# A change to a kernel

A Trainium2 kernel in raw Bass. Each change is traced through the code before it is run; then its result is given, and at the end why.

## The inputs

From the reference program:

~~~python
kernel_name = 'mk_xattn_ffn_d2_seqx_r4_e7d21c'
~~~

The reference program's inputs, by name, type and shape:

~~~text
x: float32 [4, 1024, 256]
ctx_1024: float32 [4, 154, 256]
mask_Bx1x1xS2_ik0: int32 [4, 1, 1, 154]
L0_xattn_W: float32 [256, 512]
L0_xattn_b: float32 [256]
L0_ffn_Wg: float32 [8, 256]
L0_ffn_W1: float32 [8, 512, 256]
L0_ffn_W2: float32 [8, 256, 512]
L0_ffn_W3: float32 [8, 512, 256]
L1_xattn_W_out: float32 [256, 256]
L1_ffn_w_gate: float32 [768, 256]
L1_ffn_w_up: float32 [768, 256]
L1_ffn_w_down: float32 [256, 768]
~~~

## The kernel

This version passes the check below. Parts that the changes do not touch are left out, as marked.

~~~python
from contextlib import ExitStack
import numpy as np
import concourse.bass as bass
from concourse import mybir
F32 = mybir.dt.float32
F32R = mybir.dt.float32r
BF16 = mybir.dt.bfloat16
F16 = mybir.dt.float16
I32 = mybir.dt.int32
U32 = mybir.dt.uint32
I16 = mybir.dt.int16
U16 = mybir.dt.uint16
# ... lines 13 to 15 left out
P = 128
B, L, D = 4, 1024, 256
# ... lines 18 to 20 left out
DC = D // P
S2 = 154
SR = S2 - P
E, CAP, H = 8, 512, 512
HC = H // P
CT = CAP // P
# ... lines 27 to 31 left out
DIGITS = 15
QB = 32
EPS = 1e-5
STEP = 4
# ... lines 36 to 45 left out
C_ID, C_ONE, C_BLK, C_TRI = 0, P, 2 * P, 3 * P
C_IND = 4 * P
C_END = C_IND + E
# ... lines 49 to 91 left out
class Chain:
    def __init__(self, eng, sem):
        self.eng, self.sem, self.n = eng, sem, 0
    def step(self, ins):
        ins.then_inc(self.sem, 1)
        self.n += 1
    def wait(self):
        self.eng.wait_ge(self.sem, self.n)
# ... lines 100 to 167 left out
def build(nc, a, out):
    with ExitStack() as ctx:
        def sem(name):
            return ctx.enter_context(nc.semaphore(name))
        def sb(stack, name, shape, dt=F32):
            return stack.enter_context(nc.sbuf_tensor(name, shape, dt))
        bank = [ctx.enter_context(nc.psum_tensor(f"bank{i}", [P, 1024], F32)) for i in range(4)]
# ... lines 175 to 181 left out
        cst = sb(ctx, "cst", [P, C_END])
        ident = cst[:, C_ID:C_ID + P]
        ones = cst[:, C_ONE:C_ONE + P]
# ... lines 185 to 190 left out
        idx = sb(ctx, "idx", [P, E, CT], U32)
# ... lines 192 to 206 left out
        k_in, k_set, k_kb, k_hi, k_lo, w_in = (sem("key_" + n) for n in "in set kb hi lo w".split())
        g_mask, g_mk = sem("g_mask"), sem("g_mk")
# ... lines 209 to 226 left out
        def key_remainders(dve, raw, K, Kr, b, h):
            rows = slice(h * SW + 32, h * SW + 48)
            dve.wait_ge(k_hi, NKH * b + 3 * h + 3)
            dve.scalar_tensor_tensor(K[rows, :, h, :], raw[0][rows, :, 0:P], any16[rows, b:b + 1], K[rows, :, h, :].bitcast(F32),
                                     ALU.mult, ALU.subtract).then_inc(k_lo, 1)
            for o in range(2):
                dve.scalar_tensor_tensor(key_tail(Kr, rows, h, o), raw_tail(raw[0], rows, o), any16[rows, b:b + 1],
                                         key_tail(Kr, rows, h, o).bitcast(F32), ALU.mult, ALU.subtract).then_inc(k_lo, 1)
        x1 = sb(resid, "x1", [P, NT, D])
        WE = DC * H
        e0 = ctx.enter_context(ExitStack())
        wh0, wl0 = sb(e0, "wh0", [P, 3, WE], F32R), sb(e0, "wl0", [P, 3, WE], F32R)
        xg1 = sb(e0, "xg1", [P, CT, ROW])
# ... lines 240 to 243 left out
        sg = sb(l0, "sg", [P, 2 * P])
        shift = sb(l0, "shift", [P, NT])
        grid = sb(l0, "grid", [P, G_END])
        x1_out = sem("x1_out")
        with ExitStack() as st:
            RING = 4
# ... lines 250 to 254 left out
            summed = wh0[:].rearrange("p m w -> p (m w)")[:, 0:B * DC * S2].rearrange("p (b c s) -> p b c s", b=B, c=DC)
            xT = [sb(st, f"xT{i}", [P, STEP, DC, P]) for i in range(RING)]
# ... lines 257 to 266 left out
            x_in = [sem(f"x_in{n}") for n in range(B + 1)]
            xT_in = [sem(f"xT_in{i}") for i in range(RING)]
            id_in, w1_in, ctx0_in, ctx_in, w2_in, rest_in = (sem(n + "_in") for n in "id w1 ctx0 ctx w2 rest".split())
            s_dve, s_once, s_sums, s_copy, s_bias, s_csum, s_xb = (sem("s_" + n) for n in "dve once sums copy bias csum xb".split())
            s_x, s_var, s_root, s_mm, s_x1, s_st, s_t2, s_x1T, s_sc = (
                sem("s_" + n) for n in "x var root mm x1 st t2 x1T sc".split())
# ... lines 273 to 276 left out
            with nc.Block() as block:
                @block.sync
                def _(sp):
# ... lines 280 to 282 left out
                    def turned_rows(s):
                        if s >= RING:
                            sp.wait_ge(s_mm, 2 * (s - RING) + 2)
                        sp.dma_start(xT[s % RING][:], a["xT"][s]).then_inc(xT_in[s % RING], 16)
# ... lines 287 to 290 left out
                    sp.dma_start(cst[:, 0:2 * P], a["cst"][:, 0:2 * P]).then_inc(id_in, 16)
# ... lines 292 to 310 left out
                    sp.dma_start(cst[:, 2 * P:C_END], a["cst"][:, 2 * P:C_END]).then_inc(rest_in, 16)
# ... lines 312 to 316 left out
                def _(act):
# ... lines 318 to 322 left out
                    act.dma_start(xT[0][:], a["xT"][0]).then_inc(xT_in[0], 16)
# ... lines 324 to 329 left out
                    def context_sum(b):
                        for c in range(DC):
                            act.activation(summed[:, b, c, :], ctxT[:, b, c, :], ACT.Copy, accum_out=csum[:, b, c:c + 1]).then_inc(s_csum, 1)
                    def x1_turned(s):
# ... lines 334 to 336 left out
                        act.copy(x1T[s % RING][:].rearrange("p k c t -> p (k c t)"), bank[1 - s % 2][:, :]).then_inc(s_x1T, 1)
# ... lines 338 to 354 left out
                    act.copy(raw_sg[:], dots).then_inc(s_copy, 1)
                @block.vector
                def _(dve):
# ... lines 358 to 363 left out
                    def spreads(b):
                        t = slice(b * BT, (b + 1) * BT)
                        dve.wait_ge(s_x, (b + 1) * BT)
                        ch.step(dve.tensor_tensor(tmp[:, t], stats[:, t, 1], stats[:, t, 4], ALU.subtract))
# ... lines 368 to 404 left out
                    def masks_any():
# ... lines 406 to 410 left out
                        cm.step(dve.tensor_tensor(bic[:], bic[:], anyv[:].unsqueeze(2).broadcast_to([P, B, 2]), ALU.subtract))
                        cm.step(dve.tensor_scalar(anyb[:], anyv[:], sel[:, 1:2], None, ALU.mult))
                    def masks_rest():
# ... lines 414 to 416 left out
                        for b in range(B):
                            cm.step(dve.tensor_scalar(kbm[:, b, :], kbm[:, b, :], anyb[:, b:b + 1], None, ALU.subtract))
                        cm.step(dve.tensor_copy(identb[:], ident))
                        cm.step(dve.tensor_copy(identr[:], ident))
# ... lines 421 to 495 left out
                    ch.link(dve.tensor_tensor(sg[:], bank[2][:, 0:2 * P], raw_sg[:], ALU.mult))
# ... lines 497 to 517 left out
                def _(pe):
                    def times_w1(u):
# ... lines 520 to 523 left out
                        for k in range(UT):
                            for c in range(DC):
                                mm = pe.matmul(product[u % 3][:, k * D:(k + 1) * D], xT[s % RING][:, u % 2 * UT + k, c, :], wx1T[:, c, :],
                                               start=(c == 0), stop=(c == DC - 1))
                        mm.then_inc(s_mm, 1)
                    def x1_turn(s):
# ... lines 530 to 532 left out
                        for k in range(STEP):
                            for c in range(DC):
                                mm = pe.transpose(bank[1 - s % 2][:, (k * DC + c) * P:(k * DC + c + 1) * P],
                                                  x1[:, s * STEP + k, c * P:(c + 1) * P], ident)
# ... lines 537 to 579 left out
                    for k in range(2):
                        mm = pe.transpose(bank[2][:, k * P:(k + 1) * P], rx[:, k, :], ident)
                    mm.then_inc(s_sums, 1)
        NW = 2 * HIC * D + DC * HI
        wn = x1[:].rearrange("p t d -> p (t d)")[:, 0:NW]
        wblk = wn.rearrange("p (n q) -> p n q", q=QB)
        f_w, f_dve = sem("f_w"), sem("f_dve")
        flat = xr[:].rearrange("p t d -> p (t d)")
        w = [flat[:, i * 3 * WE:(i + 1) * 3 * WE].rearrange("p (m w) -> p m w", m=3) for i in range(2)]
        h = flat[:, 6 * WE:6 * WE + HC * CAP].rearrange("p (c t) -> p c t", c=HC)
# ... lines 590 to 597 stand in the diff
                                        bass.IndirectOffsetOnAxis(ap=idx[:, e, k:k + 1], axis=0)).then_inc(e_got[e % 2], 16)
        def expert_weights(eng, e, i):
            for m, name in enumerate(("w1T", "w3T", "w2T")):
                eng.dma_start(w[i][:, m, :].rearrange("p (c h) -> p c h", c=HC if m == 2 else DC),
                              a[name][bass.ds(e, 1)].rearrange("o (c p) h -> p (o c) h", p=P)).then_inc(e_w[i], 16)
        with ExitStack() as st:
            above = [sb(st, f"above{j}", [P, 2 * P]) for j in range(3)]
# ... lines 605 to 611 stand in the diff
            gt, eq, cgt, ceq = (sb(st, n, [P, 2 * P]) for n in ("gt", "eq", "cgt", "ceq"))
# ... lines 613 to 619 stand in the diff
            token = sb(st, "token", [P, CELLS, 4], F16)
            high_mark, low_mark = sb(st, "high_mark", [P, 32, 4], I16), sb(st, "low_mark", [P, 16, 4], I16)
            hot_hi = sb(st, "hot_hi", [P, CELLS, 32, 4], F16)
            hot = sb(st, "hot", [P, CELLS, 16, 4], F16)
# ... lines 624 to 630 stand in the diff
            UNIT = [float(1 << max(29 - 2 * n, 0)) for n in range(DIGITS + 1)]
# ... lines 632 to 638 stand in the diff
                    expert_weights(sp, i, i)
                for s in range(NS):
                    sp.wait_ge(d_row, s * STEP + STEP)
                    sp.dma_start(tiles(row_dram)[:, s * STEP:(s + 1) * STEP, 0:D], xn[s % 2][:]).then_inc(d_put[s % 2], 16)
                sp.wait_ge(x1_out, 16 * B)
                at = 0
                for name, n, cols in (("w_up", HIC, D), ("w_gate", HIC, D), ("w_down", DC, HI)):
                    sp.dma_start(wn[:, at:at + n * cols].rearrange("p (n w) -> p n w", n=n),
                                  a[name].rearrange("(n p) w -> p n w", p=P)).then_inc(f_w, 16)
                    at += n * cols
                sp.wait_ge(d_act, 4)
# ... lines 650 to 656 stand in the diff
                ch.step(dve.tensor_scalar(v[:], sg[:], half, 2.0, ALU.mult, ALU.mult))
                ch.step(dve.tensor_scalar(want, half, float(2 * CAP - N - 1), 0.5 * (N + 1), ALU.mult, ALU.add))
                tot.step(dve.tensor_copy(cand[:], grid[:, 0:3]))
                ch.step(dve.memset(found[:], 0.0))
                ch.wait()
                def tested(n, tests):
                    tot.wait()
                    for j in range(tests):
                        dve.tensor_scalar(above[j][:], v[:], cand[:, j:j + 1].bitcast(F32), 0.0, ALU.is_ge, ALU.add,
                                          accum_out=cnt3[:, j:j + 1]).then_inc(d_cnt, 1)
                def counted(n, tests):
                    dve.wait_ge(d_pe, n + 2)
                    tot.link(dve.tensor_scalar(got[:, 0:tests], bank[1][:, 0:tests], want, 0.0, ALU.is_ge, ALU.add, accum_out=cnt))
                def maxima(n):
                    if n == 1:
                        dve.wait_ge(d_sum, MAXES)
                        dve.tensor_reduce(emax[:], bank[2][0:1, 0:P].rearrange("o (u e) -> o e u", e=E), AX.X,
                                          ALU.max).then_inc(d_mid, 1)
                    if n == 2:
                        dve.wait_ge(d_sum, MAXROW)
                        dve.scalar_tensor_tensor(junk[:, 0:E], bank[2][:, 512:512 + E], -1.0, cst[:, C_IND:C_IND + E],
                                                 ALU.mult, ALU.mult, accum_out=negmax).then_inc(d_mid, 1)
                for n in range(DIGITS + 1):
                    tests = 3 if n < DIGITS else 1
# ... lines 681 to 683 left out
                    tested(n, tests)
# ... lines 685 to 687 left out
                    counted(n, tests)
                    if n < HIGH - 1:
                        tot.step(dve.scalar_tensor_tensor(cand[:], cnt.broadcast_to([P, 3]), UNIT[n], base[:, n % 2, :], ALU.mult, ALU.add))
                        ch.link(dve.scalar_tensor_tensor(nxt, cnt, UNIT[n], now, ALU.mult, ALU.add))
                    elif n == HIGH - 1:
                        tot.step(dve.scalar_tensor_tensor(thr[:], cnt, UNIT[n], now, ALU.mult, ALU.add))
# ... lines 694 to 696 left out
                    elif n < DIGITS:
                        tot.link(dve.scalar_tensor_tensor(tail[:, 0:wide], cnt.broadcast_to([P, wide]), UNIT[n], base[:, n % 2, 0:wide],
                                                          ALU.mult, ALU.add))
                        tot.step(dve.tensor_tensor(cand[:, 0:wide], tail[:, 0:wide], thr[:].broadcast_to([P, wide]), ALU.bitwise_or))
                        ch.link(dve.scalar_tensor_tensor(nxt, cnt, UNIT[n], now, ALU.mult, ALU.add))
                    else:
                        tot.link(dve.tensor_tensor(tail[:, 0:1], cnt, now, ALU.add))
                        tot.link(dve.tensor_tensor(bits.bitcast(I32), tail[:, 0:1], thr[:], ALU.bitwise_or))
                ch.link(dve.tensor_scalar(star, bits, half, 2.0, ALU.mult, ALU.mult))
                ch.step(dve.tensor_scalar(gt[:], sg[:], star, 0.0, ALU.is_gt, ALU.add, accum_out=sums[:, 0:1]))
                dve.tensor_scalar(eq[:], sg[:], star, 0.0, ALU.is_equal, ALU.add, accum_out=sums[:, 1:2]).then_inc(d_mid, 1)
# ... lines 708 to 711 left out
                dve.wait_ge(d_sum, PRIOR)
                ch.link(dve.tensor_copy(prior[:], bank[3][:, 0:4]))
                ch.step(dve.scalar_tensor_tensor(gone, prior[:, 2:3], -1.0, prior[:, 1:2], ALU.mult, ALU.subtract))
                ch.link(dve.tensor_tensor(before, prior[:, 0:1], prior[:, 1:2], ALU.add))
                ch.link(dve.tensor_scalar(need, gone, float(CAP), None, ALU.add))
                ch.step(dve.scalar_tensor_tensor(pick[:], ceq[:], need, eq[:], ALU.is_le, ALU.mult))
                ch.link(dve.scalar_tensor_tensor(slot[:], ceq[:], need, cgt[:], ALU.min, ALU.add))
                ch.link(dve.tensor_tensor(pick[:], pick[:], gt[:], ALU.add))
                dve.scalar_tensor_tensor(slot[:], slot[:], before, pick[:], ALU.add, ALU.mult).then_inc(d_mid, 1)
                dve.wait_ge(d_act, 1)
                dve.tensor_tensor_reduce(wt[:], ex[:], pick[:], 1.0, 0.0, ALU.mult, ALU.add, accum_out=sume).then_inc(d_mid, 1)
                dve.wait_ge(d_sum, SLOTS)
# ... lines 724 to 730 stand in the diff
                                      low_mark[:].unsqueeze(1).broadcast_to([P, CHUNK, 16, 4]), ALU.is_equal).then_inc(d_hot, 1)
                    dve.tensor_tensor(hot_hi[:, r], hi[:, r].unsqueeze(2).broadcast_to([P, CHUNK, 32, 4]),
                                      high_mark[:].unsqueeze(1).broadcast_to([P, CHUNK, 32, 4]), ALU.is_equal).then_inc(d_hot, 1)
                    dve.wait_ge(d_hot, 3 * c + 1)
                    dve.tensor_tensor(hot_id[:, r], hot[:, r], token[:, r].unsqueeze(2).broadcast_to([P, CHUNK, 16, 4]),
                                      ALU.mult).then_inc(d_hot, 1)
                one_hot(0)
                dve.wait_ge(d_sum, EXPS)
                dve.reciprocal(rsum, bank[1][:, 512:513]).then_inc(d_mid, 1)
                for c in range(1, CELLS // CHUNK):
                    one_hot(c)
                dve.wait_ge(d_sum, IDS)
                dve.tensor_scalar(ids[:], TOK, float(N // 2), None, ALU.add).then_inc(d_mid, 1)
                dve.wait_ge(d_sum, SPREAD)
                dve.tensor_copy(idx[:].rearrange("p (q e) k -> p q e k", q=2),
                                bank[0][:, 512:512 + E * CT].rearrange("p (e q k) -> p q e k", e=4, q=2)).then_inc(d_mid, 1)
            def search_scalar(act):
                act.preload_act_table(ACT.Exp)
                act.wait_ge(d_mid, 3)
                act.activation(ex[:], sg[:], ACT.Exp, bias=negmax).then_inc(d_act, 1)
                act.wait_ge(e_w[0], 48)
                for m in range(3):
                    act.copy(wh0[:, m, :], w[0][:, m, :]).then_inc(e_wh, 1)
                act.wait_ge(d_mid, 7)
                act.activation(wn16[:], wt[:], ACT.Copy, scale=rsum).then_inc(d_act, 1)
                act.wait_ge(d_sum, WTS)
                for k in range(2):
                    act.copy(wT[:].rearrange("p (i g k) e -> p k g i e", k=2, g=4)[:, k],
# ... lines 759 to 764 stand in the diff
                for s in range(NS):
                    if s >= 2:
                        pool.wait_ge(d_put[s % 2], 16 * (s // 2))
                    for k in range(STEP):
# ... lines 769 to 794 stand in the diff
                    if n == 1:
# ... lines 796 to 803 stand in the diff
                pe.matmul(bank[1][:, 512:513], blk, sume, start=True, stop=True).then_inc(d_sum, 1)
                pe.wait_ge(d_act, 2)
                halves(bank[2], wn16)
                for r in range(CELLS):
                    q = r % 2
                    if r % CHUNK == 0:
                        pe.wait_ge(d_hot, 3 * (r // CHUNK) + 3)
                    mm = pe.matmul(bank[3][:, 512 + q * 64:512 + (q + 1) * 64], hot_hi[:, r].rearrange("p h e -> p (h e)"),
                                   hot_id[:, r].rearrange("p l e -> p (l e)"), start=(r == 0), stop=(r >= CELLS - 2), skip_group_check=True)
                mm.then_inc(d_sum, 1)
                pe.wait_ge(d_mid, 8)
                for e in range(4):
                    for g in range(CT):
                        mm = pe.matmul(bank[0][32 * g:32 * g + 32, 512 + 2 * CT * e:512 + 2 * CT * (e + 1)],
# ... lines 818 to 826 stand in the diff
            wi = x1[:].rearrange("p t d -> p (t d)")[:, NW:NW + NW // 2].bitcast(I16)
            QE = NW // QB // E
            wmax, winv = sb(se, "wmax", [P, QE]), sb(se, "winv", [P, QE])
            wh, wl = [wh0, sb(se, "wh1", [P, 3, WE], F32R)], [wl0, sb(se, "wl1", [P, 3, WE], F32R)]
            xh, xl = ([sb(se, f"x{part}{i}", [P, DC, CAP], F32R) for i in range(2)] for part in "hl")
            hh, hl = (sb(se, f"h{part}", [P, HC, CAP], F32R) for part in "hl")
            xg = [xg0, xg1]
            yw = [wdownT[:].rearrange("p c d -> p (c d)")[:, 0:CT * D].rearrange("p (k d) -> p k d", k=CT),
                  sb(se, "yw1", [P, CT, D])]
            gate = [wgateT[:].rearrange("p c n -> p (c n)")[:, i * CAP:(i + 1) * CAP] for i in range(2)]
            se.close()
            e0.close()
            e_free = sem("e_free")
            e_turn = sem("e_turn")
# ... lines 841 to 845 left out
            PUT, YW = 16 * CT * E, 2 * CT + E * CT
# ... lines 847 to 866 left out
            v_in = [sem(f"v_in{i}") for i in range(2)]
            f_in = [sem(f"f_in{s}") for s in range(NQ)]
            f_st, f_norm, f_cp, f_wt, f_rs, f_one = (sem("f_" + n) for n in "st norm cp wt rs one".split())
# ... lines 870 to 874 left out
            ACT_WORK = {"q": ("qt", 1), "c": ("tb", 2), "f": ("at", -1), "o": ("out", 0), "k": ("key", 0), "Q": ("qt", 0), "C": ("tb", 1),
                        "x": ("xt", 0), "W": ("split", 0)}
# ... lines 877 to 903 left out
            full, done = [sem(f"pair_full{i}") for i in range(2)], [sem(f"pair_done{i}") for i in range(2)]
            s_full, p_done, v_done, o_done, t_done, n_rec, n_done = (sem("a_" + n) for n in "s p v o t rec n".split())
            q_q, q_qb, q_qx, q_x3, q_st = (sem("q_" + n) for n in "q qb qx x3 st".split())
# ... lines 907 to 915 left out
            def attention_sync(sp):
                sp.wait_ge(e_yw, YW)
                value_loads(sp, 0)
                sp.dma_start(woT[:], a["woT"].rearrange("(c p) e -> p c e", p=P)).then_inc(w_in, 16)
                sp.wait_ge(e_put, PUT)
# ... lines 921 to 936 left out
            def attention_gpsimd(pool):
                def split(s):
                    pool.wait_ge(q_q, s * QT + QT)
                    if s:
                        wait_full(pool, "qt", s - 1, QT - 1)
                    pool.tensor_copy(qx[:, :, :, 0:HD], q[:]).then_inc(q_qx, 1)
                    pool.tensor_copy(qx[:, :, :, 2 * HD:3 * HD], q[:]).then_inc(q_qx, 1)
                    pool.wait_ge(q_qx, s * 3 + 1)
                    pool.tensor_tensor(qx[:, :, :, HD:2 * HD], q[:], qx[:, :, :, 0:HD].bitcast(F32), ALU.subtract).then_inc(q_qx, 1)
                pool.wait_ge(e_yw, YW)
# ... lines 947 to 951 left out
                split(0)
                split(1)
                for s in range(NQ):
                    if s + 2 < NQ:
                        split(s + 2)
            def attention_vector(dve):
# ... lines 958 to 974 left out
                def queries(s):
                    if s:
                        wait_full(dve, "tb", s - 1, 0)
                    for k in range(QT):
                        t = s * QT + k
                        dve.tensor_scalar(qb[:, k, :, 0:HD], xr[:, t, :].rearrange("p (h d) -> p h d", d=HD),
                                          mean[:, t:t + 1], rstd[:, t:t + 1], ALU.subtract, ALU.mult).then_inc(q_qb, 1)
                    if s:
                        dve.wait_ge(q_qx, s * 3)
                    for k in range(QT):
                        t = s * QT + k
                        dve.tensor_scalar(q[:, k, :, :], xr[:, t, :].rearrange("p (h d) -> p h d", d=HD),
                                          mean[:, t:t + 1], rstd[:, t:t + 1], ALU.subtract, ALU.mult).then_inc(q_q, 1)
# ... lines 988 to 1024 left out
                def normal(s):
                    dve.wait_ge(f_in[s], 32)
                    for t in range(s * QT, (s + 1) * QT):
                        dve.tensor_scalar(xr[:, t, :], xr[:, t, :], mean[:, t:t + 1], rstd[:, t:t + 1],
                                          ALU.subtract, ALU.mult).then_inc(h_xn, 1)
# ... lines 1030 to 1066 left out
            def attention_scalar(act):
# ... lines 1068 to 1075 left out
                def cast(s):
                    if s < NQ:
# ... lines 1078 to 1081 left out
                        act.copy(qTb[:].rearrange("p k g t -> p (k g t)"), pair[i][:].bitcast(BF16)).then_inc(done[i], 1)
                def turned(s, f):
                    if s < NQ:
                        i, n = TURN["qt", s, f]
                        act.wait_ge(full[i], n + 1)
                        if s >= 2:
                            act.wait_ge(s_full, (s - 1) * UNITS)
                        act.copy(qT[s % 2][:, 2 * f:2 * f + 2, :, :].rearrange("p n k t -> p (n k t)"), pair[i][:]).then_inc(done[i], 1)
                def outputs(n):
                    if 0 <= n < NQ * G:
# ... lines 1092 to 1094 left out
                        act.copy(ob[n % 2], O_[n % 2]).then_inc(o_done, 1)
                def features(s):
                    if s >= 0:
# ... lines 1098 to 1101 left out
                        act.copy(attT.rearrange("p c t -> p (c t)"), pair[i][:]).then_inc(done[i], 1)
                def normal_turned(b):
                    i, n = TURN["xt", b, 0]
                    act.wait_ge(full[i], n + 1)
                    act.copy(xnT[:, b, :], pair[i][:]).then_inc(done[i], 1)
                for i, wT in enumerate((wupT, wgateT)):
                    for c in range(DC):
                        act.wait_ge(f_wt, i * DC + c + 1)
                        act.copy(wT[:, c, :], bank[i * DC + c][:, 0:HI]).then_inc(f_cp, 1)
                for g in range(2):
                    act.wait_ge(f_wt, 2 * DC + g + 1)
                    act.wait_ge(e_put, PUT - 16 * CT)
                    act.copy(wdownT[:, g * 3:g * 3 + 3, :], bank[g][:, 0:3 * D].rearrange("p (c d) -> p c d", c=3)).then_inc(f_cp, 1)
                def filler(kind, s):
# ... lines 1116 to 1118 left out
                    if kind == "qt" and s < NQ:
                        turned(s, i)
# ... lines 1121 to 1126 left out
                    if kind == "split":
                        act.wait_ge(f_cp, 2 * DC)
                        act.copy(uwh[:], wgateT[:].rearrange("p c n -> p (c n)")).then_inc(u_wh, 1)
# ... lines 1130 to 1142 left out
            def attention_tensor(pe):
# ... lines 1144 to 1223 left out
                def turn_back(n):
# ... lines 1225 to 1227 left out
                    for k in range(QT):
                        mm = pe.transpose(O_[n % 2][:, k * P:(k + 1) * P], ob[n % 2][:, k * P:(k + 1) * P], ident)
                    mm.then_inc(t_done, 1)
                def features(s):
# ... lines 1232 to 1235 left out
                    for c in range(DC):
                        for k in range(QT):
                            mm = pe.transpose(dst[:, c * QN + k * P:c * QN + (k + 1) * P], att[:, k, c * P:(c + 1) * P], ident)
                    mm.then_inc(sent, 1)
                def project(s, half):
                    if s < 0:
                        return
                    if half == 0:
# ... lines 1244 to 1262 left out
                pe.wait_ge(e_yw, YW)
# ... lines 1264 to 1324 left out
                uwh, uwl = (sb(first, f"uw{part}", [P, DC * HI], F32R) for part in "hl")
# ... lines 1326 to 1334 left out
            oh, ol = ([sb(fs, f"o{part}{i}", [P, FW], F32R) for i in range(3)] for part in "hl")
# ... lines 1336 to 1354 left out
            PK_G, PK_U, PK_P = NS, NS + 2 * FT, NS + 3 * FT + 1
            PK_O = NS + 4 * FT + 2
            h_xn, h_am, y_dve, y_pe, y_ch, y_qs = (sem(n) for n in "h_xn h_am y_dve y_pe y_ch y_qs".split())
            u_wh, u_wl, u_x, u_h, u_l, u_lp, u_mm, u_f, u_am, u_um = (sem("u_" + n) for n in "wh wl x h l lp mm f am um".split())
            u_y = sem("u_y")
            u_ring = [sem(f"u_ring{s}") for s in range(KEPT)]
            k_gq, k_sg, k_sq, k_p, k_top, k_uq, k_p2, k_om = (sem("k_" + n) for n in "gq sg sq p top uq p2 om".split())
            k_home = [sem(f"k_home{n}") for n in range(SPILL)]
            m_w, m_i, m_h, m_l, m_t, m_y = (sem("m_" + n) for n in "w i h l t y".split())
            m_x, m_out, m_end = ([sem(f"m_{n}{i}") for i in range(2)] for n in ("x", "out", "end"))
            def ffn_sync(sp):
# ... lines 1366 to 1393 left out
                for half in range(2):
                    sp.wait_ge(m_y, NS + half)
                    t = slice(DOWN[i] * STEP + 2 * half, DOWN[i] * STEP + 2 * half + 2)
                    sp.dma_start(tiles(out)[:, t, :], y[i % 2][:, half * TB:(half + 1) * TB].rearrange("p (k d) -> p k d", k=2)).then_inc(m_end[half], 16)
                sp.wait_ge(m_out[0], 16 * (NS // 2))
                sp.wait_ge(m_out[1], 16 * (NS // 2 - 1))
                for half in range(2):
                    sp.wait_ge(m_end[half], 16)
            def ffn_gpsimd(pool):
# ... lines 1403 to 1407 left out
                for s in range(2, NS):
# ... lines 1409 to 1412 left out
                    pool.tensor_tensor(ux[s % 2][:, 1, :], xnT[:, s, :], ux[s % 2][:, 0, :].bitcast(F32), ALU.subtract).then_inc(u_lp, 1)
# ... lines 1414 to 1420 left out
            def ffn_vector(dve):
# ... lines 1422 to 1431 left out
                def remainders(wT, cols, n):
                    dve.wait_ge(u_wh, n)
                    dve.tensor_tensor(uwl[:].rearrange("p (c n) -> p c n", c=DC)[:, :, cols], wT[:, :, cols],
                                      uwh[:].rearrange("p (c n) -> p c n", c=DC)[:, :, cols].bitcast(F32), ALU.subtract).then_inc(u_wl, 1)
# ... lines 1436 to 1442 left out
                def lower(s):
                    dve.wait_ge(u_h, s + 1)
                    dve.tensor_tensor(ux[s % 2][:, 1, :], uxi[s % 2], ux[s % 2][:, 0, :].bitcast(F32), ALU.subtract).then_inc(u_l, 1)
# ... lines 1446 to 1486 left out
                def minus_product(n):
                    dve.wait_ge(k_sq, n + 1)
                    dve.tensor_tensor_reduce(gslot[n], gq[n % 3], sq[n % 3], -1.0, 0.0, ALU.mult, ALU.max,
                                             accum_out=peak[:, PK_P + n:PK_P + n + 1]).then_inc(k_p, 1)
# ... lines 1491 to 1515 left out
                dve.tensor_tensor(uwl[:], wdownT[:].rearrange("p c d -> p (c d)"), uwh[:].bitcast(F32), ALU.subtract).then_inc(m_w, 1)
# ... lines 1517 to 1532 left out
                def added_half(half):
                    i, cols = NS - 1, slice(half * TB, (half + 1) * TB)
                    dve.wait_ge(m_t, FT + half)
                    if half == 0:
# ... lines 1537 to 1545 left out
                for t in range(FT):
# ... lines 1547 to 1551 left out
                    dve.tensor_tensor(ol[t % 3][:], oi[t % 6], oh[t % 3][:].bitcast(F32), ALU.subtract).then_inc(m_l, 1)
                added_half(0)
                added_half(1)
            def ffn_scalar(act):
                def upper(s):
# ... lines 1557 to 1559 left out
                    act.copy(ux[s % 2][:, 0, :], uxi[s % 2]).then_inc(u_h, 1)
# ... lines 1561 to 1566 left out
                def up_out(r):
# ... lines 1568 to 1570 left out
                    act.copy(uslot[r], bank[r % PAIRS][:]).then_inc(u_f, 1)
# ... lines 1572 to 1574 left out
                for s in range(NS):
                    for j in range(PAIRS):
                        n = s * PAIRS + j
                        act.wait_ge(u_mm, n + 1)
                        act.copy(gslot[n], bank[j][:]).then_inc(u_f, 1)
                        if j == 0 and s + 2 < NS:
                            integers(s + 2)
                        if s == NS - 1:
                            cols = slice(j * 2 * P, (j + 1) * 2 * P)
                            act.copy(uwh[:].rearrange("p (c n) -> p c n", c=DC)[:, :, cols], wupT[:, :, cols]).then_inc(u_wh, 1)
# ... lines 1585 to 1607 left out
                act.copy(uwh[:], wdownT[:].rearrange("p c d -> p (c d)")).then_inc(m_w, 1)
# ... lines 1609 to 1621 left out
                def out_upper(t):
# ... lines 1623 to 1625 left out
                    act.copy(oh[t % 3][:], oi[t % 6]).then_inc(m_h, 1)
# ... lines 1627 to 1634 left out
            def ffn_tensor(pe):
                def spread(i, cols):
                    pe.wait_ge(y_dve, 2 * i + 1)
                    for c in range(cols):
                        mm = pe.transpose(bank[3][0:1, c * P:(c + 1) * P], amax[:, c:c + 1], ident)
# ... lines 1640 to 1707 left out
            with nc.Block() as block:
                @block.sync
                def _(sp):
                    def weights(e, i):
                        sp.wait_ge(e_wl, e * 3 + 3)
                        expert_weights(sp, e, i)
                    search_sync(sp)
                    sp.wait_ge(e_got[1], 16 * CT)
# ... lines 1716 to 1721 left out
                def _(pool):
                    def gathered(e):
                        if e >= 2:
                            pool.wait_ge(e_xT, e + 1)
                            pool.wait_ge(e_yw, e * CT + CT)
                        gather(pool, e, xg[e % 2])
                    def scattered(e):
                        pool.wait_ge(e_yw, e * CT + 3 * CT)
                        for k in range(CT):
                            pool.indirect_dma_start(x2_dram, bass.IndirectOffsetOnAxis(ap=idx[:, e, k:k + 1], axis=0),
                                                    yw[e % 2][:, k, :], None, compute_op=ALU.add).then_inc(e_put, 16)
                        pool.wait_ge(e_put, e * (16 * CT) + 16 * CT)
                        pool.sem_inc(e_free, 1)
                    search_gpsimd(pool)
                    pool.sem_inc(e_free, 2)
# ... lines 1737 to 1744 left out
                def _(dve):
                    def weights_lo(e, i, m):
                        dve.wait_ge(e_wh, e * 3 + m + 1)
                        dve.tensor_tensor(wl[i][:, m, :], w[i][:, m, :], wh[i][:, m, :].bitcast(F32), ALU.subtract).then_inc(e_wl, 1)
                    def rows_lo(e, i):
                        dve.wait_ge(e_xh, e + 2)
                        dve.tensor_tensor(xl[i][:].rearrange("p c t -> p (c t)"), bank[0][:],
                                          xh[i][:].rearrange("p c t -> p (c t)").bitcast(F32), ALU.subtract).then_inc(e_xl, 1)
                    def h_lo(e, c):
                        dve.wait_ge(e_hh, e * HC + c + 1)
                        dve.tensor_tensor(hl[:, c, :], h[:, c, :], hh[:, c, :].bitcast(F32), ALU.subtract).then_inc(e_hl, 1)
# ... lines 1756 to 1770 left out
                    def expert(e, i, more):
                        block_scales(e)
                        for c in range(HC):
                            dve.wait_ge(e_gate, e * HC + c + 1)
                            dve.wait_ge(e_hl, e * HC + c + 1)
                            dve.tensor_tensor(h[:, c, :], gate[c % 2][:], bank[2][:, (c % 2) * CAP:(c % 2 + 1) * CAP],
                                              ALU.mult).then_inc(e_hT, 1)
# ... lines 1778 to 1781 left out
                            if more and c:
                                weights_lo(e + 1, 1 - i, c - 1)
                        h_lo(e, HC - 1)
                        if more:
                            rows_lo(e + 1, 1 - i)
                        dve.wait_ge(e_y, e + 3)
                        dve.wait_ge(e_free, e + 1)
                        dve.sem_inc(e_turn, 1)
                        for k in range(CT):
                            dve.tensor_scalar(yw[i][:, k, :], bank[3][:, k * D:(k + 1) * D], xg[i][:, k, bass.ds(D + e, 1)],
                                              None, ALU.mult).then_inc(e_yw, 1)
                    search_vector(dve)
                    dve.sem_inc(e_hT, 2)
                    dve.sem_inc(e_hl, HC)
# ... lines 1796 to 1802 stand in the diff
                    attention_vector(dve)
                    ffn_vector(dve)
                @block.scalar
                def _(act):
                    def weights_hi(e, i, m):
                        act.wait_ge(e_w[i], e * 24 + (48 - 24 * i))
                        act.wait_ge(e_y, e + 1)
                        act.copy(wh[i][:, m, :], w[i][:, m, :]).then_inc(e_wh, 1)
                    def rows_hi(e, i):
                        act.wait_ge(e_xT, e + 3)
                        act.copy(xh[i][:].rearrange("p c t -> p (c t)"), bank[0][:, :]).then_inc(e_xh, 1)
                    def h_hi(e, c):
                        act.wait_ge(e_hT, e * HC + c + 3)
                        act.wait_ge(e_y, e + 2)
                        act.copy(hh[:, c, :], h[:, c, :]).then_inc(e_hh, 1)
                    def gates(e, i, more):
                        for c in range(HC):
                            act.wait_ge(e_h, e * HC + c + 1)
                            act.wait_ge(e_hT, e * HC + c + 1)
                            act.activation(gate[c % 2][:], bank[1][:, (c % 2) * CAP:(c % 2 + 1) * CAP],
                                           ACT.Silu).then_inc(e_gate, 1)
                            if more and c < 3:
                                weights_hi(e + 1, 1 - i, c)
                            h_hi(e, c)
# ... lines 1827 to 1834 stand in the diff
                @block.tensor
                def _(pe):
                    search_tensor(pe)
                    pe.sem_inc(e_xT, 2)
                    pe.sem_inc(e_y, 2)
                    def turned(e, i):
                        pe.wait_ge(e_got[i], e * (8 * CT) + (16 * CT - 8 * CT * i))
                        pe.wait_ge(e_xl, e + 1)
                        for c in range(DC):
                            for k in range(CT):
                                mm = pe.transpose(bank[0][:, c * CAP + k * P:c * CAP + (k + 1) * P],
                                                  xg[i][:, k, c * P:(c + 1) * P], ident)
                        mm.then_inc(e_xT, 1)
                    def ffn(e, i, more):
                        pe.wait_ge(e_xl, e + 2)
                        pe.wait_ge(e_wl, e * 3 + 9)
                        for c in range(HC):
                            pe.wait_ge(e_hT, e * HC + c + 1)
                            for m in range(2):
                                parts = [(wp, xp, d) for d in range(DC) for wp, xp in ((wh, xh), (wl, xh), (wh, xl))]
                                for n, (wp, xp, d) in enumerate(parts):
                                    mm = pe.matmul(bank[1 + m][:, (c % 2) * CAP:(c % 2 + 1) * CAP],
                                                   wp[i][:, m, d * H + c * P:d * H + (c + 1) * P], xp[i][:, d, :],
                                                   start=(n == 0), stop=(n == len(parts) - 1))
                            mm.then_inc(e_h, 1)
                        if more:
                            turned(e + 1, 1 - i)
                        pe.wait_ge(e_yw, e * CT + 2 * CT)
                        for c in range(HC):
                            pe.wait_ge(e_hl, e * HC + HC + c + 1)
                            for k in range(CT):
                                for n, (hp, wp) in enumerate(((hh, wh), (hh, wl), (hl, wh))):
                                    mm = pe.matmul(bank[3][:, k * D:(k + 1) * D], hp[:, c, k * P:(k + 1) * P],
# ... lines 1868 to 1874 stand in the diff
    return nc
def kernel(x, ctx_1024, mask_Bx1x1xS2_ik0, L0_xattn_W, L0_xattn_b, L0_ffn_Wg, L0_ffn_W1, L0_ffn_W2, L0_ffn_W3,
           L1_xattn_W_out, L1_ffn_w_gate, L1_ffn_w_up, L1_ffn_w_down):
    import concourse.bacc as bacc
    from concourse.bass_utils import run_bass_kernel_spmd as run
    def turned(w):
        return np.ascontiguousarray(np.swapaxes(np.asarray(w), -1, -2))
    cst, grid = constants()
    arrays = {
        "x": np.ascontiguousarray(np.asarray(x).reshape(N, D)),
        "xT": np.ascontiguousarray(np.asarray(x).reshape(NS, STEP, P, DC, P).transpose(0, 4, 1, 3, 2)),
# ... lines 1886 to 1888 left out
        "wx1T": turned(np.asarray(L0_xattn_W)[:, :D]), "wx2T": turned(np.asarray(L0_xattn_W)[:, D:]),
        "b": np.ascontiguousarray(L0_xattn_b), "wgT": turned(L0_ffn_Wg),
        "w1T": turned(L0_ffn_W1), "w2T": turned(L0_ffn_W2), "w3T": turned(L0_ffn_W3),
        "woT": turned(L1_xattn_W_out),
        "w_gate": np.ascontiguousarray(L1_ffn_w_gate), "w_up": np.ascontiguousarray(L1_ffn_w_up),
        "w_down": np.ascontiguousarray(L1_ffn_w_down),
        "cst": cst, "grid": grid,
# ... lines 1896 to 1903 left out
~~~

## The check

Each version is built for the chip and then run in the instruction-level simulator with its race detector on. The run must end, and the outputs must be finite and agree with the reference within bounds. A version can fail by a data race, a semaphore race, a deadlock, NaN or inf, wrong values, a read of memory that it has not written, or a refusal by the build. The simulator fills memory that was never written with NaN and refuses most reads of bytes that still belong to an earlier tile.

## Change 1, to the kernel above

~~~diff
--- before.py
+++ after.py
@@ -590,8 +590,8 @@
         e_w = [sem(f"e_w{i}") for i in range(2)]
         xg0 = wupT[:].rearrange("p c n -> p (c n)")[:, 0:CT * ROW].rearrange("p (k r) -> p k r", k=CT)
         e_got = [sem(f"e_got{i}") for i in range(2)]
-        e_xT, e_xh, e_xl, e_h, e_gate, e_hT, e_hh, e_hl, e_y, e_yw, e_put, e_wh, e_wl = (
-            sem("e_" + n) for n in "xT xh xl h gate hT hh hl y yw put wh wl".split())
+        e_xT, e_xh, e_xl, e_h, e_gate, e_hT, e_hh, e_hl, e_y, e_yw, e_put, e_wh, e_wl, e_half = (
+            sem("e_" + n) for n in "xT xh xl h gate hT hh hl y yw put wh wl half".split())
         def gather(pool, e, dst):
             for k in range(CT):
                 pool.indirect_dma_start(dst[:, k, :], None, row_dram,
@@ -605,7 +605,8 @@
             cand, tail = sb(st, "cand", [P, 3], I32), sb(st, "tail", [P, 3], I32)
             base = sb(st, "base", [P, 2, 3])
             thr = sb(st, "thr", [P, 1], I32)
-            cnt3 = sb(st, "cnt3", [P, 3])
+            cnt3, cnt0 = sb(st, "cnt3", [P, 3], BF16), sb(st, "cnt0", [P, 1], BF16)
+            blk16, tri16 = sb(st, "blk16", [P, P], BF16), sb(st, "tri16", [P, P], BF16)
             got = sb(st, "got", [P, 3])
             v, ex = sb(st, "v", [P, 2 * P]), sb(st, "ex", [P, 2 * P])
             junk = sb(st, "junk", [P, 2 * P])
@@ -613,7 +614,7 @@
             slot, wt, wn16 = sb(st, "slot", [P, 2 * P]), sb(st, "wt", [P, 2 * P]), sb(st, "wn16", [P, 2 * P])
             pick = sb(st, "pick", [P, 2 * P])
             small, found = sb(st, "small", [P, 32]), sb(st, "found", [P, 2])
-            sums, prior = sb(st, "sums", [P, 2]), sb(st, "prior", [P, 4])
+            sums, prior = sb(st, "sums", [P, 2], BF16), sb(st, "prior", [P, 4])
             emax = sb(st, "emax", [1, E])
             CELLS, CHUNK = 2 * P // 4, 16
             hi, lo = sb(st, "hi", [P, CELLS, 4], I16), sb(st, "lo", [P, CELLS, 4], I16)
@@ -624,7 +625,7 @@
             hot_id = sb(st, "hot_id", [P, CELLS, 16, 4], F16)
             wT = sb(st, "wT", [P, NT, E])
             ids = sb(st, "ids", [P, 2, 16, 4])
-            half, cnt0, want, cnt, rowmax, negmax, star, need, sume, rsum, bits, gone, before = (small[:, i:i + 1] for i in range(13))
+            half, want, cnt, rowmax, negmax, star, need, sume, rsum, bits, gone, before = (small[:, i:i + 1] for i in range(12))
             d_dve, d_cnt, d_pe, d_act, d_out = (sem(n) for n in ("d_dve", "d_cnt", "d_pe", "d_act", "d_out"))
             d_tot, d_mid, d_row, d_sum, d_hot, d_place = (sem("d_" + n) for n in "tot mid row sum hot place".split())
             d_put = [sem(f"d_put{i}") for i in range(2)]
@@ -632,7 +633,6 @@
             HIGH = 12
             onesw = ones[:, 0:1].broadcast_to([P, 2 * P])
             TOK = bank[3][:, 512:512 + P].rearrange("p (q l e) -> p q l e", q=2, e=4)
-            WARM = 12
             MAXES, MAXROW, PRIOR, SLOTS, EXPS, WTS, IDS, SPREAD = range(1, 9)
             def search_sync(sp):
                 for i in range(2):
@@ -650,7 +650,7 @@
                 sp.dma_start(tiles(row_dram)[:, :, D:ROW], wT[:]).then_inc(d_out, 16)
             def search_vector(dve):
                 ch, tot = Chain(dve, d_dve), Chain(dve, d_tot)
-                dve.tensor_scalar(junk[:], sg[:], 0.0, 0.0, ALU.is_ge, ALU.add, accum_out=cnt0).then_inc(d_cnt, 1)
+                dve.tensor_scalar(junk[:], sg[:], 0.0, 0.0, ALU.is_ge, ALU.add, accum_out=cnt0[:]).then_inc(d_cnt, 1)
                 dve.tensor_reduce(rowmax, sg[:], AX.X, ALU.max).then_inc(d_mid, 1)
                 dve.wait_ge(d_pe, 1)
                 ch.link(dve.tensor_scalar(half, bank[1][:, 0:1], CAP - 0.5, 0.5, ALU.is_ge, ALU.subtract))
@@ -724,7 +724,7 @@
                 ch.link(dve.tensor_scalar(hi[:].rearrange("p r e -> p (r e)"), bank[0][:, 0:2 * P], 1.0 / 16, -17.0 / 32, ALU.mult, ALU.add))
                 ch.link(dve.scalar_tensor_tensor(lo[:].rearrange("p r e -> p (r e)"), hi[:].rearrange("p r e -> p (r e)"), -16.0,
                                                  bank[0][:, 0:2 * P], ALU.mult, ALU.add))
-                dve.wait_ge(d_place, 3)
+                dve.wait_ge(d_place, 5)
                 def one_hot(c):
                     r = slice(c * CHUNK, (c + 1) * CHUNK)
                     dve.tensor_tensor(hot[:, r], lo[:, r].unsqueeze(2).broadcast_to([P, CHUNK, 16, 4]),
@@ -759,6 +759,8 @@
                              bank[2][:, k * P:(k + 1) * P].rearrange("p (g i e) -> p g i e", g=4, e=E)).then_inc(d_act, 1)
                 act.preload_act_table(ACT.Silu)
             def search_gpsimd(pool):
+                pool.tensor_copy(blk16[:], cst[:, C_BLK:C_BLK + P]).then_inc(d_place, 1)
+                pool.tensor_copy(tri16[:], cst[:, C_TRI:C_TRI + P]).then_inc(d_place, 1)
                 pool.tensor_copy(high_mark[:].rearrange("p h e -> p (h e)"), grid[:, G_PLACE:G_END]).then_inc(d_place, 1)
                 pool.tensor_scalar(low_mark[:].rearrange("p h e -> p (h e)"), grid[:, G_PLACE:G_PLACE + P // 2], 1.0, None, ALU.add).then_inc(d_place, 1)
                 pool.tensor_copy(token[:].rearrange("p r e -> p (r e)"), grid[:, G_TOKEN:G_PLACE]).then_inc(d_place, 1)
@@ -769,26 +771,24 @@
                         t = s * STEP + k
                         pool.tensor_scalar(xn[s % 2][:, k, :], x1[:, t, :], rstd[:, t:t + 1], shift[:, t:t + 1],
                                            ALU.mult, ALU.add).then_inc(d_row, 1)
-                for m in range(3):
-                    pool.wait_ge(e_wh, m + 1)
-                    pool.tensor_tensor(wl0[:, m, :], w[0][:, m, :], wh0[:, m, :].bitcast(F32), ALU.subtract).then_inc(e_wl, 1)
                 for i in range(2):
                     pool.wait_ge(d_put[i], 16 * (NS // 2))
                 pool.wait_ge(d_out, 16)
                 pool.wait_ge(d_mid, 9)
                 gather(pool, 0, xg0)
             def search_tensor(pe):
-                blk, tri = cst[:, C_BLK:C_BLK + P], cst[:, C_TRI:C_TRI + P]
+                blk = cst[:, C_BLK:C_BLK + P]
                 def halves(dst, src):
                     for k in range(2):
                         mm = pe.transpose(dst[:, k * P:(k + 1) * P], src[:, k * P:(k + 1) * P], ident)
                     mm.then_inc(d_sum, 1)
                 pe.wait_ge(d_cnt, 1)
-                pe.matmul(bank[1][:, 0:1], blk, cnt0, start=True, stop=True).then_inc(d_pe, 1)
+                pe.wait_ge(d_place, 2)
+                pe.matmul(bank[1][:, 0:1], blk16[:], cnt0[:], start=True, stop=True).then_inc(d_pe, 1)
                 for n in range(DIGITS + 1):
                     tests = 3 if n < DIGITS else 1
                     pe.wait_ge(d_cnt, 3 * n + tests + 1)
-                    pe.matmul(bank[1][:, 0:tests], blk, cnt3[:, 0:tests], start=True, stop=True).then_inc(d_pe, 1)
+                    pe.matmul(bank[1][:, 0:tests], blk16[:], cnt3[:, 0:tests], start=True, stop=True).then_inc(d_pe, 1)
                     if n == 0:
                         pe.wait_ge(d_mid, 1)
                         pe.transpose(bank[2][0:1, 0:P], rowmax, ident).then_inc(d_sum, 1)
@@ -796,8 +796,8 @@
                         pe.wait_ge(d_mid, 2)
                         pe.matmul(bank[2][:, 512:512 + E], ones[0:1, :], emax[:], start=True, stop=True).then_inc(d_sum, 1)
                 pe.wait_ge(d_mid, 4)
-                pe.matmul(bank[3][:, 0:2], tri, sums[:], start=True, stop=True)
-                pe.matmul(bank[3][:, 2:4], blk, sums[:], start=True, stop=True).then_inc(d_sum, 1)
+                pe.matmul(bank[3][:, 0:2], tri16[:], sums[:], start=True, stop=True)
+                pe.matmul(bank[3][:, 2:4], blk16[:], sums[:], start=True, stop=True).then_inc(d_sum, 1)
                 pe.wait_ge(d_mid, 5)
                 halves(bank[0], slot)
                 pe.wait_ge(d_mid, 6)
@@ -818,9 +818,9 @@
                                        ident.rearrange("p (h e) -> p h e", e=4)[:, :, e], ids[:, :, CT * g:CT * g + CT, e],
                                        start=True, stop=True, skip_group_check=True)
                 mm.then_inc(d_sum, 1)
-                for n in range(WARM):
-                    pe.matmul(bank[1][:, 0:512], hot_hi[:, n].rearrange("p h e -> p (h e)"),
-                              hot_id[:, 8 * n % 48:8 * n % 48 + 8].rearrange("p r l e -> p (r l e)"), start=True, stop=True)
+                for r in range(24):
+                    pe.matmul(bank[1][:, 0:512], hot_hi[:, r].rearrange("p h e -> p (h e)"),
+                              hot_id[:, 8 * r % 56:8 * r % 56 + 8].rearrange("p r l e -> p (r l e)"), start=True, stop=True)
         l0.close()
         with ExitStack() as st:
             se = st.enter_context(ExitStack())
@@ -1796,7 +1796,12 @@
                     dve.sem_inc(e_yw, 2 * CT)
                     dve.sem_inc(e_wl, 6)
                     dve.sem_inc(e_xl, 1)
-                    rows_lo(0, 0)
+                    for m in range(3):
+                        weights_lo(0, 0, m)
+                    for c in range(DC):
+                        dve.wait_ge(e_xh, c + 1)
+                        ins = dve.tensor_tensor(xl[0][:, c, :], bank[0][:, c * CAP:(c + 1) * CAP], xh[0][:, c, :].bitcast(F32), ALU.subtract)
+                    ins.then_inc(e_xl, 1)
                     dve.wait_ge(f_w, 48)
                     dve.sem_inc(f_dve, 1)
                     chained(dve, E, expert)
@@ -1827,8 +1832,9 @@
                         if more:
                             rows_hi(e + 1, 1 - i)
                     search_scalar(act)
-                    act.sem_inc(e_xh, 1)
-                    rows_hi(0, 0)
+                    for c in range(DC):
+                        act.wait_ge(e_half, c + 1)
+                        act.copy(xh[0][:, c, :], bank[0][:, c * CAP:(c + 1) * CAP]).then_inc(e_xh, 1)
                     chained(act, E, gates)
                     attention_scalar(act)
                     ffn_scalar(act)
@@ -1868,7 +1874,14 @@
                                                    wp[i][:, 2, c * D:(c + 1) * D], start=(c == 0 and n == 0 and k % 2 == 0),
                                                    stop=(c == HC - 1 and n == 2), skip_group_check=True)
                         mm.then_inc(e_y, 1)
-                    turned(0, 0)
+                    pe.wait_ge(e_got[0], 16 * CT)
+                    for c in range(DC):
+                        for k in range(CT):
+                            mm = pe.transpose(bank[0][:, c * CAP + k * P:c * CAP + (k + 1) * P], xg[0][:, k, c * P:(c + 1) * P], ident)
+                        mm.then_inc(e_half, 1)
+                    pe.sem_inc(e_xT, 1)
+                    for m in range(6):
+                        pe.matmul(bank[1][:, 0:CAP], wh0[:, m % 3, 0:P], wh0[:, m % 3, 0:CAP], start=True, stop=True)
                     chained(pe, E, ffn)
                     attention_tensor(pe)
                     ffn_tensor(pe)
~~~

### Trace

1. Hunks in order.
 - A new semaphore `e_half` is created.
 - `cnt3` becomes BF16, `cnt0` becomes its own BF16 tile, and `blk16`/`tri16` (BF16 [P,P]) are added.
 - `sums` becomes BF16.
 - The `small` list drops `cnt0` (13 to 12 views), and `WARM` goes.
 - The first count writes `cnt0[:]`.
 - The vector wait on `d_place` goes 3 to 5.
 - Pool gains two casts at its head and loses the three `wl0` subtractions with their `e_wh` waits.
 - PE waits `d_place` 2 and uses the bf16 matrices.
 - The warm loop becomes 24 matmuls.
 - Vector takes `weights_lo(0, 0, m)` and a halved `rows_lo`.
 - Scalar takes halved copies.
 - PE unrolls `turned(0, 0)`, adds a `sem_inc(e_xT, 1)`, and adds six matmuls on `wh0` into `bank[1]`.

2. Names. The list is half, want, cnt, rowmax, negmax, star, need, sume, rsum, bits, gone, before: twelve names against `range(12)`. `cnt0` is read only by the first matmul. `tri` is read only where `tri16` replaces it. `blk` stays for the `sume` matmul. `WARM` had one printed use, now gone.

3. Exactness. Each row has 2*P = 256 columns, so a count is an integer from 0 to 256. BF16 holds 8 significant bits, so 256 is exact and all below it are too. Both `sums` columns have the same bound. The matrices come from `constants()`, whose body is left out; their use as a block sum and a prior-row sum points to 0/1 entries. Products add in fp32 PSUM. The total compared with `want` is therefore the same as before.

4. Does a BF16 `accum_out` break a rule? VectorE computes in FP32 internally, according to the Trainium skill's VectorE page, and the destination is SBUF, so the 4-byte PSUM write rule does not apply. Matmul operands are both BF16, as `hot_hi` and `hot_id` are both F16. Whether the builder's low-precision check covers this accumulator, or whether an unprinted line permits it, is not visible. This remains a risk, with no line showing a refusal.

5. `d_place`. Pool increments are blk16 1, tri16 2, high_mark 3, low_mark 4, token 5. PE needs 2 before its first bf16 matmul, and `tri16` is used later on the same queue. Vector needs 5, matching all three old tiles. All increments are Pool's. The casts read `cst` columns loaded under `rest_in` in the earlier Block; the earlier PE reads of those columns also sat in this second Block with no wait on that load. The wait itself lies in left-out lines.

6. `cnt3` reuse. Test n+1 writes it after `counted` waits `d_pe` n+2, that is after matmul n has read it. The increments still run 1 for cnt0, then three each: n=0 waits 4, n=7 waits 25, n=15 waits 45+1+1 = 47. Unchanged counts.

7. Warm loop. r=0 takes hot_id 0:8, r=6 takes 48:56, r=7 takes 0:8, r=23 takes 16:24. All are below CELLS = 64 and written. Output is `bank[1][:, 0:512]`, one 2 KiB bank. The `rsum` read is at column 512, the other physical bank. Vector's last `counted` read of columns 0:1 precedes `d_mid` 4, which PE has waited for.

8. Removed Pool block. Gone with it are `e_wh` waits 1 to 3 before `gather(0)`. What needed them? The new six matmuls read `wh0`, written by ScalarE. In `search_scalar` those three copies stand before `act.activation(wn16...)`, whose increment makes `d_act` 2, and PE waits `d_act` 2 before `halves(bank[2], wn16)`. The PSUM page calls the ScalarE queue strict FIFO, and engine-attached updates fire on completion, so `wh0` is written before PE passes that wait. Columns 0:P and 0:CAP lie inside WE = 1024, and 512 fp32 outputs fill one bank.

9. `e_wl`. Before: Pool 3 plus vector 6 gives 9. Now vector gives 6, then 3 more after `e_wh` 1, 2, 3. `ffn(0)` waits 9. `weights(2, 0)` on sync waits 2*3+3 = 9, so `w[0]` is not reloaded until vector has read it, and the ScalarE read comes before through `e_wh`. ScalarE increments `e_wh` inside its search and does not depend on this vector work, so no cycle appears.

10. The halved start. PE transposes c=0 into `bank[0]` columns 0:512 and `e_half` becomes 1; ScalarE copies it and `e_xh` becomes 1; vector reads the same half. Meanwhile PE writes columns 512:1024, a different physical bank, and ScalarE reads that only at `e_half` 2. Vector reads half c only after `e_xh` c+1, when ScalarE has left it. No two engines share a bank.

11. PE lost the `e_xl` 1 wait. Is vector finished with `bank[0]`? Its last read is the `idx` copy, `d_mid` 9 (rowmax, emax, negmax, eq, slot, wt, rsum, ids, idx). Pool waits `d_mid` 9 before `gather(0)`, and PE waits `e_got[0]` 16*CT. That orders it. The same path covers `xh[0]`, which may lie over search buffers: vector's last search work is `d_mid` 9, the DMAs are covered by `d_put` and `d_out`, and PE's warm reads precede its transposes in order. `xl[0]` follows `e_xh`.

12. Totals afterwards. `e_xh` is 2, so `rows_lo(1)` still waits 3. `e_xl` is 1+1 = 2, satisfying `ffn(0)` and the `turned(1, 1)` wait of 2; the second subtraction carries the increment after the first on the same queue. `e_xT` is 2+1 = 3.

13. The plain `sem_inc(e_xT, 1)` is a sequencer increment, which by the PSUM page does not signal that the transposes completed. Who trusts value 3? `gathered(2)` does, but it also waits `e_yw` 2*4+4 = 12, reached only after expert 0's products wait `e_y` 3, which PE raises after those transposes. `rows_hi(1, 1)` waits 4, reached only with the completion of `turned(1, 1)`. Nothing relies on the early increment.

14. Space grows by about 512 bytes per partition for the two matrices; the total cannot be formed from the printed lines.

15. Weighing. No fault follows from the printed code. The riskiest new access is the PE read of `wh0`, closed by `pe.wait_ge(d_act, 2)` behind the ScalarE copies. The remaining doubt is a refusal of the BF16 accumulators. The forecast is a pass.

Verdict before the run: it passes the check (chance of passing: 77 in 100).

### Result

The version passed the check.

## Why change 1 passed

A near version failed with a data race:

~~~text
RaceCondition: Single-core race (core 0)
WRITE(xh0) without proper synchronization with prior op READ(hot_hi) which is PE instruction #313, but this WRITE is only synchronized with PE instructions through #312.
Prior Instruction I-4930 :  PE Matmult out=[dt.float32@bank1_set:[[1024, 128], [1, 512]]] in=[dt.float16@hot_id_set:[[4096, 128], [1, 512]], dt.float16@hot_hi_set:[[8192, 128], [1, 128]]] start_tensor_calc=True stop_tensor_calc=True tile_size=(128, 128) tile_position=(0, 0) 
Current Instruction I-3389 : ACT TensorCopy wait:S[e_half]>=2 out=[dt.float32r@xh0_set+512:[[1024, 128], [1, 512]]] in=[dt.float32@bank0_set+512:[[1024, 128], [1, 512]]]  update:S[e_xh]++1
~~~

From that version to this one:

~~~diff
--- before.py
+++ after.py
@@ -819,7 +819,5 @@
                                        start=True, stop=True, skip_group_check=True)
                 mm.then_inc(d_sum, 1)
-                warmed(pe, 24)
-            def warmed(pe, n):
-                for r in range(n):
+                for r in range(24):
                     pe.matmul(bank[1][:, 0:512], hot_hi[:, r].rearrange("p h e -> p (h e)"),
                               hot_id[:, 8 * r % 56:8 * r % 56 + 8].rearrange("p r l e -> p (r l e)"), start=True, stop=True)
@@ -1883,5 +1881,6 @@
                         mm.then_inc(e_half, 1)
                     pe.sem_inc(e_xT, 1)
-                    warmed(pe, 6)
+                    for m in range(6):
+                        pe.matmul(bank[1][:, 0:CAP], wh0[:, m % 3, 0:P], wh0[:, m % 3, 0:CAP], start=True, stop=True)
                     chained(pe, E, ffn)
                     attention_tensor(pe)
~~~

The place that could most easily break is the six matmuls placed after the halved transposes. ScalarE writes `xh[0]` at `e_half` 1 and 2, and those counts say nothing about PE instructions issued later.

In the near version, `warmed(pe, 6)` stood there and read `hot_hi`. The message names that pair: `WRITE(xh0)` against `READ(hot_hi)`, PE instruction #313, with the copy on `e_half` 2 synchronized only through #312. `xh0` reuses bytes of the closed search stack.

Here the six matmuls read `wh0[:, m % 3, ...]` instead. `wh0` lives on `e0`, still open when `xh` is allocated on `se`, so no `xh` write lands on it. Its data come from ScalarE copies that precede the `wn16` activation, and PE has waited `d_act` 2. Its next rewrite, `weights_hi` for expert 2, waits `e_y` 3, which PE raises after these matmuls.

The 24 matmuls that still read `hot_hi` stand before the transposes. The Trainium skill's TensorE page says matmuls complete in program order, so `e_half` covers them. The rule, from the message and the code: of an engine's compute reads, a semaphore incremented by its compute instruction orders a reused buffer's write only after those issued up to its increment.

On a chip. No chip run of this version is shown, and a pass in the simulator leaves that open.

The trace in hindsight. The forecast was right. Steps 8 and 11 decided it: step 8 orders the `wh0` write before the read, and step 11 places the 24 `hot_hi` reads before the transposes. Neither asks whether the six later reads could meet a new tile's write, which is the near version's race; the open `e0` stack closes it. The counts 25, 47, 9, 12 and the nine `d_mid` increments recount correctly. Step 3 rested on the left-out body of `constants()`, and step 9 on a call `weights(2, 0)` that is not printed. The pass settles for this checker the doubts on BF16 `accum_out` (step 4) and on space (step 14).

To carry over. When filler matmuls are placed after the instruction whose semaphore releases another engine, check that their operands lie in memory that engine's next writes cannot reuse, as well as that the operands were written first.
